# Rework of the start-up phase: five-slot weight staging, weight low parts shared between Vector and GpSimd, and a reordered opening for tiles 0 and 1

A Trainium2 kernel in raw Bass, reviewed for correctness before it was run.

## The reference

~~~python
import numpy as np
import jax
import jax.numpy as jnp
def _softmax(x, axis=-1):
    return jax.nn.softmax(x, axis=axis)
def _gelu(x):
    return jax.nn.gelu(x, approximate=True)
def _silu(x):
    return jax.nn.silu(x)
def _sigmoid(x):
    return jax.nn.sigmoid(x)
def _layernorm(x, axis=-1, eps=1e-05):
    m = jnp.mean(x, axis=axis, keepdims=True)
    v = jnp.var(x, axis=axis, keepdims=True)
    return (x - m) / jnp.sqrt(v + eps)
def _scatter_add(tgt, idx, src, axis=0):
    return tgt.at[idx].add(src)
def _segment_sum(src, seg, n):
    return jax.ops.segment_sum(src, seg, n)
kernel_name = 'mk_seq_postln_d1_jaxref_r4_f7f307'
def setup_inputs(seed: int=0):
    np.random.seed(seed)
    _w = jnp.asarray
    def _L0_attn_setup():
        import jax, jax.numpy as jnp
        import numpy as np
        N_HEAD = 16
        key = jax.random.key(seed)
        k1, k2, k3, k4, k5 = jax.random.split(key, 5)
        B, T, C = (8, 512, 256)
        hs = C // N_HEAD
        return {'ids': jax.random.normal(k1, (B, T, C), dtype=jnp.float32), 'qkv_w': jax.random.normal(k2, (3 * hs, C), dtype=jnp.float32) * C ** (-0.5), 'qkv_b': jax.random.normal(k3, (3 * hs,), dtype=jnp.float32) * 0.02, 'proj_w': jax.random.normal(k4, (C, C), dtype=jnp.float32) * C ** (-0.5), 'proj_b': jax.random.normal(k5, (C,), dtype=jnp.float32) * 0.02}
    _L0_attn_in = _L0_attn_setup()
    def _L0_ffn_setup():
        import jax, jax.numpy as jnp
        import numpy as np
        H_DIM, E_DIM = (256, 128)
        N_SHARED, N_ROUTED, TOP_K = (2, 16, 4)
        B, S = (4, 512)
        key = jax.random.key(seed)
        ks = jax.random.split(key, 6)
        sc = 1.0 / np.sqrt(H_DIM)
        ec = 1.0 / np.sqrt(E_DIM)
        return {'x': jax.random.normal(ks[0], (B, S, H_DIM), dtype=jnp.float32), 'shared_up': jax.random.uniform(ks[1], (N_SHARED, E_DIM, H_DIM), jnp.float32, -sc, sc), 'shared_down': jax.random.uniform(ks[2], (N_SHARED, H_DIM, E_DIM), jnp.float32, -ec, ec), 'routed_up': jax.random.uniform(ks[3], (N_ROUTED, E_DIM, H_DIM), jnp.float32, -sc, sc), 'routed_down': jax.random.uniform(ks[4], (N_ROUTED, H_DIM, E_DIM), jnp.float32, -ec, ec), 'router_w': jax.random.uniform(ks[5], (N_ROUTED, H_DIM), jnp.float32, -sc, sc)}
    _L0_ffn_in = _L0_ffn_setup()
    _d = {'L0_attn_ids': _L0_attn_in['ids'], 'L0_attn_qkv_w': _L0_attn_in['qkv_w'], 'L0_attn_qkv_b': _L0_attn_in['qkv_b'], 'L0_attn_proj_w': _L0_attn_in['proj_w'], 'L0_attn_proj_b': _L0_attn_in['proj_b'], 'L0_ffn_shared_up': _L0_ffn_in['shared_up'], 'L0_ffn_shared_down': _L0_ffn_in['shared_down'], 'L0_ffn_routed_up': _L0_ffn_in['routed_up'], 'L0_ffn_routed_down': _L0_ffn_in['routed_down'], 'L0_ffn_router_w': _L0_ffn_in['router_w']}
    _x0 = _d['L0_attn_ids']
    _d['L0_attn_ids'] = jax.random.normal(jax.random.fold_in(jax.random.key(seed), 1), (4, 2048, 256), dtype=_x0.dtype)
    del _x0
    return _d
def reference(L0_attn_ids, L0_attn_qkv_w, L0_attn_qkv_b, L0_attn_proj_w, L0_attn_proj_b, L0_ffn_shared_up, L0_ffn_shared_down, L0_ffn_routed_up, L0_ffn_routed_down, L0_ffn_router_w):
    def _L0_attn_ref(ids, qkv_w, qkv_b, proj_w, proj_b):
        import jax, jax.numpy as jnp
        import numpy as np
        N_HEAD = 16
        B, T, C = ids.shape
        hs = qkv_w.shape[0] // 3
        qkv = ids @ qkv_w.T + qkv_b
        q, k, v = jnp.split(qkv, 3, axis=-1)
        wei = jnp.einsum('btd,bsd->bts', q, k)
        tril = jnp.tril(jnp.ones((T, T), dtype=bool))
        wei = jnp.where(tril, wei, jnp.float32(0.0))
        out_h = jnp.einsum('bts,bsd->btd', wei, v)
        out = jnp.tile(out_h, (1, 1, N_HEAD))
        return out @ proj_w.T + proj_b
    def _L0_ffn_ref(x, shared_up, shared_down, routed_up, routed_down, router_w):
        import jax, jax.numpy as jnp
        import numpy as np
        H_DIM, E_DIM = (256, 128)
        N_SHARED, N_ROUTED, TOP_K = (2, 16, 4)
        B, S = (4, 512)
        b, s, h = x.shape
        xt = x.reshape(-1, h)
        up_s = jnp.einsum('th,seh->tse', xt, shared_up)
        shared = jnp.einsum('tse,she->th', jax.nn.gelu(up_s, approximate=False), shared_down)
        probs = jax.nn.softmax(xt @ router_w.T, axis=-1)
        topk_p, topk_i = jax.lax.top_k(probs, TOP_K)
        gate = jnp.zeros_like(probs).at[jnp.arange(xt.shape[0])[:, None], topk_i].add(topk_p)
        up_r = jnp.einsum('th,reh->tre', xt, routed_up)
        act = jax.nn.gelu(up_r, approximate=False) * gate[:, :, None]
        routed = jnp.einsum('tre,rhe->th', act, routed_down)
        return (shared + routed).reshape(b, s, h)
    x = L0_attn_ids
    x = _layernorm(x + _L0_attn_ref(x, L0_attn_qkv_w, L0_attn_qkv_b, L0_attn_proj_w, L0_attn_proj_b), axis=-1)
    x = _layernorm(x + _L0_ffn_ref(x, L0_ffn_shared_up, L0_ffn_shared_down, L0_ffn_routed_up, L0_ffn_routed_down, L0_ffn_router_w), axis=-1)
    return x
_drawn_inputs = setup_inputs
def setup_inputs(seed=0):
    import zlib
    import numpy as np
    out = dict(_drawn_inputs(seed))
    spreads = {}
    factors = {'L0_attn_proj_b': 200.0}
    for name, (base, spread) in spreads.items():
        noise = np.random.default_rng([zlib.crc32(name.encode()), seed]).standard_normal(out[name].shape)
        drawn = base * np.exp(spread * noise) if base else spread * noise
        out[name] = jnp.asarray(drawn.astype(out[name].dtype))
    for name, factor in factors.items():
        out[name] = (out[name] * factor).astype(out[name].dtype)
    return out
~~~

## The kernel before

This version passed the check below.

Parts that the change does not touch are left out, as marked.

~~~python
from contextlib import ExitStack
import concourse.bass as bass
from concourse import mybir
ALU = mybir.AluOpType
ACT = mybir.ActivationFunctionType
AX = mybir.AxisListType
F32 = mybir.dt.float32
F32R = mybir.dt.float32r
P = 128
B, SEQ, C = 4, 2048, 256
HS = 16
HEADS = C // HS
QD = 32
NQ = P // QD
NSH, NRT, TOPK = 2, 16, 4
NE = NSH + NRT
KH = C // P
T = 512
NCH = T // P
NT = B * SEQ // T
TPB = SEQ // T
LAG = 3
NUP = 3
RING = 6
GRP = 4
NG = NRT // GRP
PAD = 8 - TOPK
WCH = 3
OPEN = 2 * LAG
EPS = 1e-5
EULER = 2.718281828459045
def build(nc, x, xt, qkv_wt, qkv_b, proj_wt, proj_b, up_t, down_t, router_t, out):
    ctx = ExitStack()
    with ctx:
        def sb(name, shape, dt=F32):
            return ctx.enter_context(nc.sbuf_tensor(name, shape, dt))
        def bank(name):
            return ctx.enter_context(nc.psum_tensor(name, [P, 512], F32))
        def sem(name):
            return ctx.enter_context(nc.semaphore(name))
        up_hi, up_lo = (sb(n, [P, NE, KH, P], F32R) for n in ("up_hi", "up_lo"))
        dn_hi, dn_lo = (sb(n, [P, NE, C], F32R) for n in ("dn_hi", "dn_lo"))
        gates = sb("gates", [P, NRT, T])
        stage = gates[:, :, :].rearrange("p r t -> p (r t)")
        w_heads = stage[:, 4 * WCH * C:4 * WCH * C + HEADS * C].rearrange("d (n f) -> d n f", n=HEADS)
        x1t_hi, x1t_lo = (sb(n, [P, 2, KH, T], F32R) for n in ("x1t_hi", "x1t_lo"))
        h_gelu = sb("h_gelu", [P, NUP, T])
        h_hi, h_lo = (sb(n, [P, RING, T], F32R) for n in ("h_hi", "h_lo"))
        x_tok = sb("x_tok", [P, NCH, C])
        x_t = sb("x_t", [P, KH, T])
        x1_tok = sb("x1_tok", [P, 2, NCH, C])
        pre_ln = sb("pre_ln", [P, NCH, C])
        y_t = sb("y_t", [P, KH, T])
        out_tok = sb("out_tok", [P, NCH, C])
        w_rout = out_tok[:, 0, 0:KH * NRT].rearrange("p (k e) -> p k e", k=KH)
        w_qkv = sb("w_qkv", [P, KH, 3 * HS])
        b_qkv = sb("b_qkv", [P, 3 * HS])
        qkv = sb("qkv", [P, 3, NCH, NQ, QD])
# ... lines 59 to 67 left out
        keep = sb("keep", [HS, 2])
        rt_st = sb("rt_st", [P, KH, P], F32R)
        lg_t = sb("lg_t", [P, T])
        logits = sb("logits", [P, NCH, NRT])
# ... lines 72 to 76 left out
        probs = sb("probs", [P, NCH, NRT + PAD])
        top8 = sb("top8", [P, NCH, 8])
        chosen = sb("chosen", [P, NCH, 8])
        unchosen = sb("unchosen", [P, NCH, NRT + PAD])
        gate_tok = sb("gate_tok", [P, NCH, NRT])
        bearer = sb("bearer", [P, 1])
        gate_t = sb("gate_t", [NRT, T])
        gate_dram = nc.dram_tensor("gate_dram", [NRT, T], F32).ap()
        acc = [bank(f"acc{h}") for h in range(KH)]
        up_ps = [bank(f"up_ps{i}") for i in range(NUP)]
        m0, m1, m2 = (bank(f"m{i}") for i in range(3))
        xt_in, x_in, small_in, heads_in = sem("xt_in"), sem("x_in"), sem("small_in"), sem("heads_in")
        w_in = [sem(f"w_in{c}") for c in range(NE // WCH)]
        gate_out = sem("gate_out")
        gate_in = [sem(f"gate_in{g}") for g in range(NG)]
        out_dma = sem("out_dma")
        CONSTS, FIRST_CONSTS = 16, 4
        consts, w_hi_done, w_lo_done = sem("consts"), sem("w_hi_done"), sem("w_lo_done")
        heads_clear, wsum_done = sem("heads_clear"), sem("wsum_done")
        up_done = sem("up_done")
        down_done = sem("down_done")
        acc0_done = sem("acc0_done")
        qkv_ps, qkt_ps, ds_ps, scores_ps = sem("qkv_ps"), sem("qkt_ps"), sem("ds_ps"), sem("scores_ps")
        ot_ps, proj_ps, x1t_ps = sem("ot_ps"), sem("proj_ps"), sem("x1t_ps")
        lgt_ps, logits_ps = sem("lgt_ps"), sem("logits_ps")
        gatet_ps, back_ps = sem("gatet_ps"), sem("back_ps")
        gelu_done = sem("gelu_done")
        hi_done = sem("hi_done")
        qhi_done, khi_done, ohi_done = sem("qhi_done"), sem("khi_done"), sem("ohi_done")
        shi_done = sem("shi_done")
        acc0_out, gatet_done, lgt_done = sem("acc0_out"), sem("gatet_done"), sem("lgt_done")
        x1hi_done = sem("x1hi_done")
        gated = sem("gated")
        lo_done = sem("lo_done")
        qkv_done = sem("qkv_done")
        qk_split, s_split, o_split = sem("qk_split"), sem("s_split"), sem("o_split")
        masked, acc1_out = sem("masked"), sem("acc1_out")
        kept = sem("kept")
# ... lines 115 to 119 left out
        class Norm:
            def __init__(self, n):
# ... lines 122 to 136 left out
                self.rstd_done = sem(f"{n}_rstd_done")
                self.shift_done = sem(f"{n}_shift_done")
                self.done = sem(f"{n}_done")
        ln1, ln2 = Norm("ln1"), Norm("ln2")
        exp_done = sem("exp_done")
        x_v = x.rearrange("(n c p) f -> n p c f", p=P, c=NCH)
        out_v = out.rearrange("(n c p) f -> n p c f", p=P, c=NCH)
        tokens = [slice(c * P, (c + 1) * P) for c in range(NCH)]
        halves = tokens
        def wait(eng, s, count):
            if not isinstance(count, int) or count > 0:
                eng.wait_ge(s, count)
        def two_halves(ps):
            return ps[:, :].rearrange("p (c f) -> p c f", c=2)
        block = ctx.enter_context(nc.Block())
        @block.sync
        def _(sp):
            sp.dma_start(x_t[:, :, :], xt[0]).then_inc(xt_in, 16)
            sp.dma_start(w_qkv[:, :, :], qkv_wt).then_inc(small_in, 16)
            sp.dma_start(b_qkv[:, :], qkv_b.partition_broadcast(P)).then_inc(small_in, 16)
            sp.wait_ge(heads_clear, 1)
            for k in range(NQ):
                sp.dma_start(w_heads[k * QD:k * QD + HS], proj_wt).then_inc(heads_in, 16)
                sp.dma_start(w_heads[k * QD + HS:k * QD + HS + 1, 0, :], proj_b.rearrange("(a f) -> a f", a=1))\
                    .then_inc(heads_in, 16)
            sp.dma_start(w_rout, router_t).then_inc(out_dma, 16)
            sp.dma_start(x_tok[:, :, :], x_v[0]).then_inc(x_in, 16)
            def load_weights(c):
                n = WCH * C
                if c >= 2:
                    sp.wait_ge(w_lo_done, 3 + 2 * (c - 1))
                at = (c % 2) * 2 * n
                es = slice(c * WCH, (c + 1) * WCH)
                sp.dma_start(stage[:, at:at + n].rearrange("p (r k e) -> p r k e", r=WCH, k=KH),
                             up_t[:, es]).then_inc(w_in[c], 16)
                sp.dma_start(stage[:, at + n:at + 2 * n].rearrange("p (r f) -> p r f", r=WCH),
                             down_t[:, es]).then_inc(w_in[c], 16)
            def load_xt(p):
                wait(sp, qkv_ps, p)
                sp.dma_start(x_t[:, :, :], xt[p]).then_inc(xt_in, 16)
            def load_x(p):
                wait(sp, ln1.summed, 2 * p)
                sp.dma_start(x_tok[:, :, :], x_v[p]).then_inc(x_in, 16)
            def store(q):
                wait(sp, ln2.done, NCH * (q + 1))
                sp.dma_start(out_v[q], out_tok[:, :, :]).then_inc(out_dma, 16)
            def spread_gates(p):
                for g in range(NG):
                    wait(sp, gate_in[g], 16 * p)
                wait(sp, gatet_done, p + 1)
                sp.dma_start(gate_dram[:, :], gate_t[:, :]).then_inc(gate_out, 16)
                sp.wait_ge(gate_out, 16 * (p + 1))
                for g in range(NG):
                    wait(sp, gated, NRT * (p - 1) + GRP * (g + 1))
                    src = gate_dram[g * GRP:(g + 1) * GRP, :].rearrange("r t -> (r t)").partition_broadcast(P)
                    sp.dma_start(gates[:, g * GRP:(g + 1) * GRP, :].rearrange("p r t -> p (r t)"), src)\
                        .then_inc(gate_in[g], 16)
            for c in range(2):
                load_weights(c)
            load_xt(1)
            load_x(1)
            for c in range(2, NE // WCH):
                load_weights(c)
            sp.wait_ge(w_lo_done, 3 + 2 * (NE // WCH))
            spread_gates(0)
            load_xt(2)
            load_x(2)
            spread_gates(1)
            with sp.Fori(2, NT - 1) as i:
                load_xt(i + 1)
                store(i - 2)
                load_x(i + 1)
                spread_gates(i)
            store(NT - 3)
            spread_gates(NT - 1)
            store(NT - 2)
            store(NT - 1)
            sp.wait_ge(out_dma, 16 * (NT + 1))
        @block.gpsimd
        def _(pool):
            def zero(buf):
                return pool.memset(buf.bitcast(mybir.dt.uint32), 0)
            zero(qkv[:, :, :, :, :]).then_inc(consts, 1)
            zero(ident[:, :]).then_inc(consts, 1)
            pool.wait_ge(consts, 2)
            pool.memset(qkv[:, 0, :, :, HS:HS + 1], 1.0).then_inc(consts, 1)
            pool.affine_select(out=ident[:, :], in_=ident[:, :], compare_op=ALU.not_equal, fill=1.0,
                               base=0, pattern=[[-1, P]], channel_multiplier=1).then_inc(consts, 1)
            for buf in (keep[:, :], state[:, :, :], rt_st[:, :, :], one_st[:, :, :, :]):
                zero(buf).then_inc(consts, 1)
            for buf, value in ((causal[:, :], 1.0), (euler[:, :], EULER), (mhalf[:, :], -0.5),
                               (probs[:, :, :], -1.0), (chosen[:, :, :], -1.0)):
                pool.memset(buf, value).then_inc(consts, 1)
            pool.wait_ge(consts, 13)
            pool.affine_select(out=causal[:, :], in_=causal[:, :], compare_op=ALU.is_ge, fill=0.0,
                               base=0, pattern=[[1, P]], channel_multiplier=-1).then_inc(consts, 1)
            ones_at = one_st[:, :, :, :].rearrange("p c k j -> p (c k) j")
            pool.affine_select(out=ones_at, in_=ones_at, compare_op=ALU.not_equal, fill=1.0,
                               base=-HS * (2 * QD + 1), pattern=[[0, NCH * NQ], [1, QD]],
                               channel_multiplier=2 * QD).then_inc(consts, 1)
            pool.wait_ge(consts, CONSTS - 1)
            pool.tensor_copy(s_st[:, :, :, :], one_st[:, :, :, :]).then_inc(consts, 1)
            pool.wait_ge(heads_in, 2 * 16 * NQ)
            n = HEADS // 2
            while n >= 1:
                dst = w_heads[:, 0:n] if n > 1 else w_proj[:, :].unsqueeze(1)
                pool.tensor_tensor(dst, w_heads[:, 0:n], w_heads[:, n:2 * n], ALU.add).then_inc(wsum_done, 1)
                if n > 1:
                    pool.wait_ge(wsum_done, HEADS.bit_length() - n.bit_length())
                n //= 2
            def rstd(ln, n):
                wait(pool, ln.var_done, n + 1)
                pool.tensor_tensor(ln.rstd[:, :], ln.var[:, :], mhalf[:, :], ALU.pow).then_inc(ln.rstd_done, 1)
            def exps(p):
                wait(pool, shift_done, p + 1)
                pool.tensor_tensor(expd[:, :, :].rearrange("p c e -> p (c e)"), euler[:, :],
                                   shifted[:, :, :].rearrange("p c e -> p (c e)"), ALU.pow).then_inc(exp_done, 1)
            rstd(ln1, 0)
            rstd(ln1, 1)
            exps(1)
            with pool.Fori(2, NT) as i:
                rstd(ln2, i - 2)
                rstd(ln1, i)
                exps(i)
            rstd(ln2, NT - 2)
            rstd(ln2, NT - 1)
        @block.scalar
        def _(act):
            def front_qk(p):
                wait(act, qkt_ps, p + 1)
                act.activation(q_st[:, :], m1[:, :], ACT.Copy).then_inc(qhi_done, 1)
                act.activation(k_st[:, :], m2[:, :], ACT.Copy).then_inc(khi_done, 1)
            def front_state(p):
                wait(act, state_done, (NCH + 1) * (p + 1))
                for k in (0, 2):
                    act.activation(s_st[k * QD:k * QD + HS, :, :, 0:HS],
                                   state[:, 0:NCH, :].unsqueeze(2).to_broadcast([HS, NCH, NQ, HS]), ACT.Copy)\
                        .then_inc(shi_done, 1)
            def front_o(p):
                wait(act, ot_ps, p + 1)
                act.activation(o_st[:, :], m1[:, :], ACT.Copy).then_inc(ohi_done, 1)
            def front_lgt(p):
                wait(act, lgt_ps, p + 1)
                act.activation(lg_t[:, :], m1[:, :], ACT.Copy).then_inc(lgt_done, 1)
            def front_x1(p, par):
                wait(act, x1t_ps, p + 1)
                for h, ps in enumerate((m0, m2)):
                    act.activation(x1t_hi[:, par, h, :], ps[:, :], ACT.Copy).then_inc(x1hi_done, 1)
            def front_gate(p):
                wait(act, gatet_ps, p + 1)
                wait(act, gate_out, 16 * p)
                act.activation(gate_t[:, :], m1[0:NRT, :], ACT.Copy).then_inc(gatet_done, 1)
            def back_acc(q):
                wait(act, acc0_done, q + 1)
                act.activation(y_t[:, 0, :], acc[0][:, :], ACT.Copy).then_inc(acc0_out, 1)
            def high(t, u):
                g = NE * t + u
# ... lines 294 to 297 left out
                wait(act, down_done, g + 1 - RING)
                act.activation(h_hi[:, u % RING, :], h_gelu[:, u % NUP, :], ACT.Copy).then_inc(hi_done, 1)
            def gelu(t, u):
                wait(act, up_done, NE * t + u + 1)
                wait(act, lo_done, NE * t + u + 1 - NUP)
                act.activation(h_gelu[:, u % NUP, :], up_ps[u % NUP][:, :], ACT.Gelu).then_inc(gelu_done, 1)
            def tile(t, par, first=False, last=False):
                for u in range(OPEN if first else 0, NE):
                    if u > 0:
                        high(t, u - 1)
                    else:
                        high(t - 1, NE - 1)
                    gelu(t, u)
                    if u == 1 and not last:
                        front_qk(t + 1)
                    if u == LAG - 1 and not first:
                        back_acc(t - 1)
                    if u == 2 and not last:
                        front_state(t + 1)
                    if not last:
                        if u == 5:
                            front_o(t + 1)
                        if u == 9 and not first:
                            front_x1(t + 1, 1 - par)
                        if u == 10:
                            front_lgt(t + 1)
                        if u == 17:
                            front_gate(t + 1)
            act.wait_ge(out_dma, 16)
            act.wait_ge(consts, CONSTS)
            act.activation(rt_st[:, :, 0:NRT], w_rout, ACT.Copy).then_inc(w_hi_done, 1)
            front_qk(0)
            front_state(0)
            n = WCH * C
            def split(c):
                act.wait_ge(w_in[c], 32)
                at = (c % 2) * 2 * n
                es = slice(c * WCH, (c + 1) * WCH)
                act.activation(up_hi[:, es].rearrange("p r k e -> p (r k e)"), stage[:, at:at + n], ACT.Copy)\
                    .then_inc(w_hi_done, 1)
                act.activation(dn_hi[:, es].rearrange("p r f -> p (r f)"), stage[:, at + n:at + 2 * n], ACT.Copy)\
                    .then_inc(w_hi_done, 1)
            act.wait_ge(wsum_done, 4)
            act.activation(w_st[:, :], w_proj[:, :], ACT.Copy).then_inc(w_hi_done, 1)
            front_o(0)
            for c in range(2):
                split(c)
            front_x1(0, 0)
            front_lgt(0)
            split(2)
            act.wait_ge(shift_done, 1)
            act.activation(expd[:, :, :], shifted[:, :, :], ACT.Exp).then_inc(exp_done, 1)
            split(3)
            front_qk(1)
            front_state(1)
            split(4)
            gelu(0, 0)
            gelu(0, 1)
            front_o(1)
            high(0, 0)
            gelu(0, 2)
            high(0, 1)
            front_gate(0)
            split(5)
            gelu(0, 3)
            gelu(0, 4)
            front_x1(1, 1)
            high(0, 2)
            gelu(0, 5)
            high(0, 3)
            high(0, 4)
            tile(0, 0, first=True)
            with act.Fori(1, NT - 1, 2) as i:
                tile(i, 1)
                tile(i + 1, 0)
            tile(NT - 1, 1, last=True)
            high(NT - 1, NE - 1)
            back_acc(NT - 1)
        @block.tensor
        def _(pe):
            def front_qkv(p):
                wait(pe, xt_in, 16 * (p + 1))
                for c in range(NCH):
                    for h in range(KH):
                        mm = pe.matmul(m0[:, c * 3 * HS:(c + 1) * 3 * HS], x_t[:, h, tokens[c]], w_qkv[:, h, :],
                                       start=h == 0, stop=h == KH - 1)
                mm.then_inc(qkv_ps, 1)
            def front_qkt(p, first=False):
                wait(pe, qkv_done, 3 * (p + 1))
                if first:
                    wait(pe, logits_done, p)
                else:
                    wait(pe, gatet_done, p)
                for c in range(NCH):
                    pe.transpose(m1[:, tokens[c]], qkv[:, 0, c].rearrange("p k j -> p (k j)"), ident[:, :])
                    mm = pe.transpose(m2[:, tokens[c]], qkv[:, 1, c].rearrange("p k j -> p (k j)"), ident[:, :])
                mm.then_inc(qkt_ps, 1)
            def front_ds(p):
                for c in range(NCH):
                    mm = pe.matmul(m0[0:HS, c * HS:(c + 1) * HS], qkv[:, 1, c, 0, 0:HS], qkv[:, 2, c, 0, 0:HS],
                                   start=True, stop=True)
                mm.then_inc(ds_ps, 1)
            def front_scores(p):
                wait(pe, qk_split, 3 * (p + 1))
                for c in range(NCH):
                    mm = pe.matmul(m1[:, tokens[c]], k_st[:, tokens[c]], q_st[:, tokens[c]], start=True, stop=True)
                mm.then_inc(scores_ps, 1)
            def front_out(p):
# ... lines 406 to 408 left out
                for c in range(NCH):
                    pe.matmul(m1[:, tokens[c]], qkv[:, 2, c].rearrange("p k j -> p (k j)"), scores[:, c, :],
                              start=True, stop=False)
                    mm = pe.matmul(m1[:, tokens[c]], s_st[:, c].rearrange("p k j -> p (k j)"), q_st[:, tokens[c]],
                                   start=False, stop=True)
                mm.then_inc(ot_ps, 1)
            def front_proj(p):
                wait(pe, o_split, p + 1)
                wait(pe, ln2.summed, 2 * (p - 1))
                for c in range(NCH):
# ... lines 419 to 421 left out
            def front_x1t(p, par):
                wait(pe, ln1.done, NCH * (p + 1))
                for h in range(KH):
                    for c in range(NCH):
                        mm = pe.transpose((m0, m2)[h][:, tokens[c]], x1_tok[:, par, c, halves[h]], ident[:, :])
                mm.then_inc(x1t_ps, 1)
            def front_lgt(p, par):
                wait(pe, x1lo_done, KH * (p + 1))
                for h in range(KH):
                    for n, b in enumerate((x1t_hi, x1t_lo)):
                        mm = pe.matmul(m1[:, :], rt_st[:, h, :], b[:, par, h, :], start=h + n == 0, stop=h + n == KH)
                mm.then_inc(lgt_ps, 1)
            def front_logits(p):
# ... lines 435 to 437 left out
                mm.then_inc(logits_ps, 1)
            def front_gatet(p):
                wait(pe, gate_done, p + 1)
                for c in range(NCH):
                    mm = pe.transpose(m1[0:NRT, tokens[c]], gate_tok[:, c, :], ident[:, :])
                mm.then_inc(gatet_ps, 1)
            def back(q, last=False):
                wait(pe, acc0_out, q + 1)
                wait(pe, acc1_out, q + 1)
# ... lines 447 to 452 left out
                mm.then_inc(back_ps, 1)
            def up(t, u, par):
                if u == 0:
                    wait(pe, x1lo_done, KH * (t + 1))
                n = 0
                for h in range(KH):
                    for a, b in ((up_hi, x1t_hi), (up_hi, x1t_lo), (up_lo, x1t_hi)):
                        mm = pe.matmul(up_ps[u % NUP][:, :], a[:, u, h, :], b[:, par, h, :],
                                       start=n == 0, stop=n == 3 * KH - 1)
                        n += 1
                mm.then_inc(up_done, 1)
            def down(t, u):
                wait(pe, lo_done, NE * t + u + 1)
                if u == 0:
                    wait(pe, acc0_out, t)
                    wait(pe, acc1_out, t)
                for h in range(KH):
                    for n, (a, b) in enumerate(((dn_hi, h_hi), (dn_hi, h_lo), (dn_lo, h_hi))):
                        mm = pe.matmul(acc[h][:, :], a[:, u, halves[h]], b[:, u % RING, :],
                                       start=u == 0 and n == 0, stop=u == NE - 1 and n == 2)
                    if u == NE - 1 and h == 0:
                        mm.then_inc(acc0_done, 1)
                mm.then_inc(down_done, 1)
            def first_up(u):
                if u % WCH == 0:
                    pe.wait_ge(w_lo_done, 3 + 2 * (u // WCH + 1))
                if u >= NUP:
                    pe.wait_ge(gelu_done, u + 1 - NUP)
                up(0, u, 0)
            def opening():
                first_up(0)
                front_qkt(1, first=True)
                first_up(1)
                front_ds(1)
                front_scores(1)
                first_up(2)
                front_out(1)
                down(0, 0)
                first_up(3)
                pe.wait_ge(o_split, 2)
                front_gatet(0)
                front_proj(1)
                down(0, 1)
                first_up(4)
                front_x1t(1, 1)
                first_up(5)
                down(0, 2)
                pe.wait_ge(gatet_done, 1)
            def tile(t, par, first=False, last=False):
                for u in range(OPEN if first else 0, NE):
                    if first:
                        first_up(u)
                    else:
                        wait(pe, gelu_done, NE * t + u + 1 - NUP)
                        up(t, u, par)
                    p = t + 1
                    if not last:
                        if u == 0:
                            front_qkv(p)
                        if u == 1:
                            front_qkt(p)
                        if u == 2:
                            front_ds(p)
                        if u == 3:
                            front_scores(p)
                    if u == 4 and not first:
                        if not last:
                            wait(pe, state_done, (NCH + 1) * (p + 1))
# ... lines 521 to 530 left out
                    elif not first:
                        down(t - 1, NE + u - LAG)
                    if not last:
                        if u == 10:
# ... lines 535 to 537 left out
                        if u == 17:
                            front_gatet(p)
            pe.wait_ge(small_in, 32)
            front_qkv(0)
            pe.wait_ge(consts, FIRST_CONSTS)
            front_qkt(0)
            front_ds(0)
            front_scores(0)
            pe.wait_ge(consts, CONSTS)
            front_out(0)
            pe.wait_ge(w_lo_done, 3)
            front_proj(0)
            front_x1t(0, 0)
            front_lgt(0, 0)
            front_qkv(1)
            front_logits(0)
            opening()
            tile(0, 0, first=True)
            with pe.Fori(1, NT - 1, 2) as i:
                tile(i, 1)
                tile(i + 1, 0)
            tile(NT - 1, 1, last=True)
            for u in range(NE - LAG, NE):
                down(NT - 1, u)
            back(NT - 1, last=True)
        @block.vector
        def _(dve):
# ... lines 565 to 586 left out
            def normalise(ln, n, dst):
# ... lines 588 to 591 left out
                for c in range(NCH):
                    dve.tensor_scalar(dst[:, c, :], pre_ln[:, c, :], ln.rstd[:, c:c + 1], ln.shift[:, c:c + 1],
                                      ALU.mult, ALU.add).then_inc(ln.done, 1)
            def front_qkv(p):
                wait(dve, qkv_ps, p + 1)
                ps = m0[:, 0:NCH * 3 * HS].rearrange("p (c f) -> p c f", c=NCH)
# ... lines 598 to 603 left out
            def front_qk(p):
# ... lines 605 to 608 left out
                lo_part(k_st, m2, 3 * QD, P).then_inc(qk_split, 1)
            def lo_part(st, src, a, b):
                return dve.tensor_tensor(st[a:b, :], src[a:b, :], st[a:b, :].bitcast(F32), ALU.subtract)
            def front_o(p):
                wait(dve, ohi_done, p + 1)
                lo_part(o_st, m1, 2 * QD, P).then_inc(o_split, 1)
            def front_state(p, even):
                wait(dve, ds_ps, p + 1)
# ... lines 617 to 629 left out
                for k in (1, 3):
                    dve.tensor_tensor(s_st[k * QD:k * QD + HS, :, :, 0:HS],
                                      state[:, 0:NCH, :].unsqueeze(2).to_broadcast([HS, NCH, NQ, HS]),
                                      s_st[0:HS, :, :, 0:HS].bitcast(F32), ALU.subtract).then_inc(s_split, 1)
                if even:
                    dve.tensor_scalar(keep[:, 1:2], keep[:, 0:1], -1.0, 1.0, ALU.mult, ALU.add).then_inc(kept, 1)
# ... lines 636 to 641 left out
            def front_norm(p):
                wait(dve, proj_ps, p + 1)
                wait(dve, x_in, 16 * (p + 1))
                wait(dve, ln2.done, NCH * (p - 1))
                norm(ln1, p, (m0, m2), x_tok)
            def front_x1lo(p, par):
                for h, ps in enumerate((m0, m2)):
                    wait(dve, x1hi_done, KH * p + h + 1)
                    dve.tensor_tensor(x1t_lo[:, par, h, :], ps[:, :], x1t_hi[:, par, h, :].bitcast(F32), ALU.subtract)\
                        .then_inc(x1lo_done, 1)
            def router_shift(p):
                wait(dve, logits_ps, p + 1)
                ps = m1[:, :].rearrange("p (c k j) -> p c j k", c=NCH, k=NQ)
                dve.tensor_reduce(logits[:, :, :], ps[:, :, 0:NRT, 0:2], AX.X, ALU.add).then_inc(logits_done, 1)
                wait(dve, logits_done, p + 1)
                dve.tensor_reduce(lmax[:, :], logits[:, :, :], AX.X, ALU.max).then_inc(lmax_done, 1)
                wait(dve, lmax_done, p + 1)
                dve.tensor_tensor(shifted[:, :, :], logits[:, :, :],
                                  lmax[:, :].unsqueeze(2).to_broadcast([P, NCH, NRT]), ALU.subtract)\
                    .then_inc(shift_done, 1)
            def router_gate(p):
                wait(dve, exp_done, p + 1)
                dve.tensor_reduce(lsum[:, :], expd[:, :, :], AX.X, ALU.add).then_inc(lsum_done, 1)
# ... lines 665 to 682 left out
            def back_acc(q):
                wait(dve, down_done, NE * (q + 1))
                dve.tensor_copy(y_t[:, 1, :], acc[1][:, :]).then_inc(acc1_out, 1)
            def back_norm(q, par, last=False):
                wait(dve, back_ps, q + 1)
                wait(dve, ln1.done, NCH * (q + 2) if not last else NCH * NT)
                norm(ln2, q, (m0, m2), x1_tok[:, par])
            def back_out(q):
                wait(dve, out_dma, 16 * (q + 1))
                normalise(ln2, q, out_tok)
            def low(t, u):
                wait(dve, hi_done, NE * t + u + 1)
                dve.tensor_tensor(h_lo[:, u % RING, :], h_gelu[:, u % NUP, :], h_hi[:, u % RING, :].bitcast(F32),
                                       ALU.subtract).then_inc(lo_done, 1)
            def gate(t, u):
                r = u - NSH
                if r % GRP == 0:
                    wait(dve, gate_in[r // GRP], 16 * (t + 1))
                wait(dve, gelu_done, NE * t + u + 1)
                dve.tensor_tensor(h_gelu[:, u % NUP, :], h_gelu[:, u % NUP, :], gates[:, r, :], ALU.mult)\
                    .then_inc(gated, 1)
            def tile(t, par, first=False, last=False):
                for u in range(OPEN if first else 0, NE):
                    if u > 0:
# ... lines 707 to 720 left out
                    if not last:
                        if u == 2:
                            front_state(p, even=par == 1)
                        if u == 3:
                            front_mask(p)
                    if not first:
                        if u == 4:
                            back_norm(t - 1, 1 - par, last)
                    if u == 5 and not last:
                        front_o(p)
                    if u == 5 and not first:
                        back_out(t - 1)
                    if not last:
                        if u == 6 and not first:
                            front_norm(p)
                        if u == 7 and not first:
                            normalise(ln1, p, x1_tok[:, 1 - par])
                        if u == 9 and not first:
                            front_x1lo(p, 1 - par)
                        if u == 11:
                            router_shift(p)
                        if u == 16:
                            router_gate(p)
            n = WCH * C
            def split(c):
                at = (c % 2) * 2 * n
                es = slice(c * WCH, (c + 1) * WCH)
                for k, (hi, lo, axes) in enumerate(((up_hi, up_lo, "p r k e -> p (r k e)"),
                                                    (dn_hi, dn_lo, "p r f -> p (r f)"))):
                    dve.wait_ge(w_hi_done, 2 + 2 * c + k + 1)
                    dve.tensor_tensor(lo[:, es].rearrange(axes), stage[:, at + k * n:at + (k + 1) * n],
                                      hi[:, es].rearrange(axes).bitcast(F32), ALU.subtract).then_inc(w_lo_done, 1)
            dve.memset(w_heads, 0.0).then_inc(heads_clear, 1)
            dve.wait_ge(small_in, 32)
            dve.wait_ge(consts, FIRST_CONSTS)
            front_qkv(0)
            dve.wait_ge(w_hi_done, 1)
            dve.tensor_tensor(rt_st[:, :, QD:QD + NRT], w_rout, rt_st[:, :, 0:NRT].bitcast(F32), ALU.subtract)\
                .then_inc(w_lo_done, 1)
            front_qk(0)
            dve.wait_ge(consts, CONSTS)
            front_state(0, even=True)
            front_mask(0)
            dve.wait_ge(w_hi_done, 2)
            lo_part(w_st, w_proj, QD, 2 * QD).then_inc(w_lo_done, 1)
            lo_part(w_st, w_proj, 3 * QD, P).then_inc(w_lo_done, 1)
            front_o(0)
            front_norm(0)
            normalise(ln1, 0, x1_tok[:, 0])
            split(0)
            front_x1lo(0, 0)
            split(1)
            router_shift(0)
            front_qkv(1)
            router_gate(0)
            split(2)
            front_qk(1)
            front_state(1, even=False)
            split(3)
            front_mask(1)
            low(0, 0)
            front_o(1)
            low(0, 1)
            split(4)
            front_norm(1)
            split(5)
            normalise(ln1, 1, x1_tok[:, 1])
            front_x1lo(1, 1)
            gate(0, 2)
            low(0, 2)
            gate(0, 3)
            low(0, 3)
            gate(0, 4)
            low(0, 4)
            gate(0, 5)
            tile(0, 0, first=True)
            with dve.Fori(1, NT - 1, 2) as i:
                tile(i, 1)
                tile(i + 1, 0)
            tile(NT - 1, 1, last=True)
            low(NT - 1, NE - 1)
            back_acc(NT - 1)
            back_norm(NT - 1, 1, last=True)
            back_out(NT - 1)
def kernel(L0_attn_ids, L0_attn_qkv_w, L0_attn_qkv_b, L0_attn_proj_w, L0_attn_proj_b, L0_ffn_shared_up,
# ... lines 806 to 827 left out
    args = [nc.dram_tensor(name, a.shape, F32, kind="ExternalInput").ap() for name, a in arrays.items()]
    out = nc.dram_tensor("out", (B * SEQ, C), F32, kind="ExternalOutput").ap()
# ... lines 830 to 833 left out
~~~

## The change

The change shortens the start of the kernel. Expert weights are staged in five slots of the `gates` buffer instead of two, so most chunks load without waiting for a slot. GpSimd computes the low parts of the last three chunks while Vector computes the first three. The openings on the Scalar, Tensor and Vector engines are reordered so that tile 0's router gates are ready early and tile 1's attention front overlaps the first expert matmuls.

~~~diff
--- before.py
+++ after.py
@@ -25,8 +25,12 @@
 GRP = 4
 NG = NRT // GRP
 PAD = 8 - TOPK
 WCH = 3
+NWC = NE // WCH
+CHUNK = 2 * WCH * C
+PWC = 3
+NSTAGE = 5
 OPEN = 2 * LAG
 EPS = 1e-5
 EULER = 2.718281828459045
 def build(nc, x, xt, qkv_wt, qkv_b, proj_wt, proj_b, up_t, down_t, router_t, out):
@@ -41,9 +45,9 @@
         up_hi, up_lo = (sb(n, [P, NE, KH, P], F32R) for n in ("up_hi", "up_lo"))
         dn_hi, dn_lo = (sb(n, [P, NE, C], F32R) for n in ("dn_hi", "dn_lo"))
         gates = sb("gates", [P, NRT, T])
         stage = gates[:, :, :].rearrange("p r t -> p (r t)")
-        w_heads = stage[:, 4 * WCH * C:4 * WCH * C + HEADS * C].rearrange("d (n f) -> d n f", n=HEADS)
+        w_heads = stage[:, 2 * CHUNK:2 * CHUNK + HEADS * C].rearrange("d (n f) -> d n f", n=HEADS)
         x1t_hi, x1t_lo = (sb(n, [P, 2, KH, T], F32R) for n in ("x1t_hi", "x1t_lo"))
         h_gelu = sb("h_gelu", [P, NUP, T])
         h_hi, h_lo = (sb(n, [P, RING, T], F32R) for n in ("h_hi", "h_lo"))
         x_tok = sb("x_tok", [P, NCH, C])
@@ -85,14 +89,15 @@
         acc = [bank(f"acc{h}") for h in range(KH)]
         up_ps = [bank(f"up_ps{i}") for i in range(NUP)]
         m0, m1, m2 = (bank(f"m{i}") for i in range(3))
         xt_in, x_in, small_in, heads_in = sem("xt_in"), sem("x_in"), sem("small_in"), sem("heads_in")
-        w_in = [sem(f"w_in{c}") for c in range(NE // WCH)]
+        w_in = [sem(f"w_in{c}") for c in range(NWC)]
         gate_out = sem("gate_out")
         gate_in = [sem(f"gate_in{g}") for g in range(NG)]
         out_dma = sem("out_dma")
         CONSTS, FIRST_CONSTS = 16, 4
         consts, w_hi_done, w_lo_done = sem("consts"), sem("w_hi_done"), sem("w_lo_done")
+        w_lo_pool = sem("w_lo_pool")
         heads_clear, wsum_done = sem("heads_clear"), sem("wsum_done")
         up_done = sem("up_done")
         down_done = sem("down_done")
         acc0_done = sem("acc0_done")
@@ -145,8 +150,18 @@
         halves = tokens
         def wait(eng, s, count):
             if not isinstance(count, int) or count > 0:
                 eng.wait_ge(s, count)
+        def staged(c, k):
+            at = c % NSTAGE * CHUNK + k * CHUNK // 2
+            return stage[:, at:at + CHUNK // 2]
+        def chunk(c, up, down):
+            es = slice(c * WCH, (c + 1) * WCH)
+            return up[:, es].rearrange("p r k e -> p (r k e)"), down[:, es].rearrange("p r f -> p (r f)")
+        def split_low(eng, c, done):
+            for k, (hi, lo) in enumerate(zip(chunk(c, up_hi, dn_hi), chunk(c, up_lo, dn_lo))):
+                eng.wait_ge(w_hi_done, 2 + 2 * c + k + 1)
+                eng.tensor_tensor(lo, staged(c, k), hi.bitcast(F32), ALU.subtract).then_inc(done, 1)
         def two_halves(ps):
             return ps[:, :].rearrange("p (c f) -> p c f", c=2)
         block = ctx.enter_context(nc.Block())
         @block.sync
@@ -161,17 +176,10 @@
                     .then_inc(heads_in, 16)
             sp.dma_start(w_rout, router_t).then_inc(out_dma, 16)
             sp.dma_start(x_tok[:, :, :], x_v[0]).then_inc(x_in, 16)
             def load_weights(c):
-                n = WCH * C
-                if c >= 2:
-                    sp.wait_ge(w_lo_done, 3 + 2 * (c - 1))
-                at = (c % 2) * 2 * n
-                es = slice(c * WCH, (c + 1) * WCH)
-                sp.dma_start(stage[:, at:at + n].rearrange("p (r k e) -> p r k e", r=WCH, k=KH),
-                             up_t[:, es]).then_inc(w_in[c], 16)
-                sp.dma_start(stage[:, at + n:at + 2 * n].rearrange("p (r f) -> p r f", r=WCH),
-                             down_t[:, es]).then_inc(w_in[c], 16)
+                for k, (src, axes) in enumerate(((up_t, "p r k e -> p (r k e)"), (down_t, "p r f -> p (r f)"))):
+                    sp.dma_start(staged(c, k), src[:, c * WCH:(c + 1) * WCH].rearrange(axes)).then_inc(w_in[c], 16)
             def load_xt(p):
                 wait(sp, qkv_ps, p)
                 sp.dma_start(x_t[:, :, :], xt[p]).then_inc(xt_in, 16)
             def load_x(p):
@@ -193,14 +201,18 @@
                         .then_inc(gate_in[g], 16)
             for c in range(2):
                 load_weights(c)
             load_xt(1)
+            sp.wait_ge(wsum_done, 4)
+            for c in range(2, NSTAGE):
+                load_weights(c)
             load_x(1)
-            for c in range(2, NE // WCH):
-                load_weights(c)
-            sp.wait_ge(w_lo_done, 3 + 2 * (NE // WCH))
+            sp.wait_ge(w_lo_done, 3 + 2)
+            load_weights(NSTAGE)
+            load_xt(2)
+            sp.wait_ge(w_lo_done, 3 + 2 * (NWC - PWC))
+            sp.wait_ge(w_lo_pool, 2 * PWC)
             spread_gates(0)
-            load_xt(2)
             load_x(2)
             spread_gates(1)
             with sp.Fori(2, NT - 1) as i:
                 load_xt(i + 1)
@@ -251,8 +263,10 @@
                 wait(pool, shift_done, p + 1)
                 pool.tensor_tensor(expd[:, :, :].rearrange("p c e -> p (c e)"), euler[:, :],
                                    shifted[:, :, :].rearrange("p c e -> p (c e)"), ALU.pow).then_inc(exp_done, 1)
             rstd(ln1, 0)
+            for c in range(NWC - PWC, NWC):
+                split_low(pool, c, w_lo_pool)
             rstd(ln1, 1)
             exps(1)
             with pool.Fori(2, NT) as i:
                 rstd(ln2, i - 2)
@@ -327,39 +341,32 @@
             act.wait_ge(consts, CONSTS)
             act.activation(rt_st[:, :, 0:NRT], w_rout, ACT.Copy).then_inc(w_hi_done, 1)
             front_qk(0)
             front_state(0)
-            n = WCH * C
             def split(c):
                 act.wait_ge(w_in[c], 32)
-                at = (c % 2) * 2 * n
-                es = slice(c * WCH, (c + 1) * WCH)
-                act.activation(up_hi[:, es].rearrange("p r k e -> p (r k e)"), stage[:, at:at + n], ACT.Copy)\
-                    .then_inc(w_hi_done, 1)
-                act.activation(dn_hi[:, es].rearrange("p r f -> p (r f)"), stage[:, at + n:at + 2 * n], ACT.Copy)\
-                    .then_inc(w_hi_done, 1)
+                for k, hi in enumerate(chunk(c, up_hi, dn_hi)):
+                    act.activation(hi, staged(c, k), ACT.Copy).then_inc(w_hi_done, 1)
             act.wait_ge(wsum_done, 4)
             act.activation(w_st[:, :], w_proj[:, :], ACT.Copy).then_inc(w_hi_done, 1)
             front_o(0)
-            for c in range(2):
+            for c in range(4):
                 split(c)
             front_x1(0, 0)
             front_lgt(0)
-            split(2)
+            split(4)
             act.wait_ge(shift_done, 1)
             act.activation(expd[:, :, :], shifted[:, :, :], ACT.Exp).then_inc(exp_done, 1)
-            split(3)
+            split(5)
+            front_gate(0)
+            gelu(0, 0)
+            gelu(0, 1)
             front_qk(1)
             front_state(1)
-            split(4)
-            gelu(0, 0)
-            gelu(0, 1)
             front_o(1)
             high(0, 0)
             gelu(0, 2)
             high(0, 1)
-            front_gate(0)
-            split(5)
             gelu(0, 3)
             gelu(0, 4)
             front_x1(1, 1)
             high(0, 2)
@@ -381,14 +388,11 @@
                     for h in range(KH):
                         mm = pe.matmul(m0[:, c * 3 * HS:(c + 1) * 3 * HS], x_t[:, h, tokens[c]], w_qkv[:, h, :],
                                        start=h == 0, stop=h == KH - 1)
                 mm.then_inc(qkv_ps, 1)
-            def front_qkt(p, first=False):
+            def front_qkt(p):
                 wait(pe, qkv_done, 3 * (p + 1))
-                if first:
-                    wait(pe, logits_done, p)
-                else:
-                    wait(pe, gatet_done, p)
+                wait(pe, gatet_done, p)
                 for c in range(NCH):
                     pe.transpose(m1[:, tokens[c]], qkv[:, 0, c].rearrange("p k j -> p (k j)"), ident[:, :])
                     mm = pe.transpose(m2[:, tokens[c]], qkv[:, 1, c].rearrange("p k j -> p (k j)"), ident[:, :])
                 mm.then_inc(qkt_ps, 1)
@@ -473,32 +477,36 @@
                     if u == NE - 1 and h == 0:
                         mm.then_inc(acc0_done, 1)
                 mm.then_inc(down_done, 1)
             def first_up(u):
+                c = u // WCH
                 if u % WCH == 0:
-                    pe.wait_ge(w_lo_done, 3 + 2 * (u // WCH + 1))
+                    if c < NWC - PWC:
+                        pe.wait_ge(w_lo_done, 3 + 2 * (c + 1))
+                    else:
+                        pe.wait_ge(w_lo_pool, 2 * (c + 1 - (NWC - PWC)))
                 if u >= NUP:
                     pe.wait_ge(gelu_done, u + 1 - NUP)
                 up(0, u, 0)
             def opening():
                 first_up(0)
-                front_qkt(1, first=True)
+                front_qkv(1)
                 first_up(1)
+                pe.wait_ge(logits_done, 1)
+                front_gatet(0)
                 front_ds(1)
+                front_qkt(1)
                 front_scores(1)
                 first_up(2)
                 front_out(1)
                 down(0, 0)
                 first_up(3)
-                pe.wait_ge(o_split, 2)
-                front_gatet(0)
                 front_proj(1)
                 down(0, 1)
                 first_up(4)
                 front_x1t(1, 1)
                 first_up(5)
                 down(0, 2)
-                pe.wait_ge(gatet_done, 1)
             def tile(t, par, first=False, last=False):
                 for u in range(OPEN if first else 0, NE):
                     if first:
                         first_up(u)
@@ -548,9 +556,8 @@
             pe.wait_ge(w_lo_done, 3)
             front_proj(0)
             front_x1t(0, 0)
             front_lgt(0, 0)
-            front_qkv(1)
             front_logits(0)
             opening()
             tile(0, 0, first=True)
             with pe.Fori(1, NT - 1, 2) as i:
@@ -740,17 +747,8 @@
                         if u == 11:
                             router_shift(p)
                         if u == 16:
                             router_gate(p)
-            n = WCH * C
-            def split(c):
-                at = (c % 2) * 2 * n
-                es = slice(c * WCH, (c + 1) * WCH)
-                for k, (hi, lo, axes) in enumerate(((up_hi, up_lo, "p r k e -> p (r k e)"),
-                                                    (dn_hi, dn_lo, "p r f -> p (r f)"))):
-                    dve.wait_ge(w_hi_done, 2 + 2 * c + k + 1)
-                    dve.tensor_tensor(lo[:, es].rearrange(axes), stage[:, at + k * n:at + (k + 1) * n],
-                                      hi[:, es].rearrange(axes).bitcast(F32), ALU.subtract).then_inc(w_lo_done, 1)
             dve.memset(w_heads, 0.0).then_inc(heads_clear, 1)
             dve.wait_ge(small_in, 32)
             dve.wait_ge(consts, FIRST_CONSTS)
             front_qkv(0)
@@ -766,25 +764,22 @@
             lo_part(w_st, w_proj, 3 * QD, P).then_inc(w_lo_done, 1)
             front_o(0)
             front_norm(0)
             normalise(ln1, 0, x1_tok[:, 0])
-            split(0)
+            split_low(dve, 0, w_lo_done)
             front_x1lo(0, 0)
-            split(1)
+            for c in range(1, NWC - PWC):
+                split_low(dve, c, w_lo_done)
             router_shift(0)
+            router_gate(0)
             front_qkv(1)
-            router_gate(0)
-            split(2)
             front_qk(1)
             front_state(1, even=False)
-            split(3)
+            low(0, 0)
             front_mask(1)
-            low(0, 0)
+            low(0, 1)
             front_o(1)
-            low(0, 1)
-            split(4)
             front_norm(1)
-            split(5)
             normalise(ln1, 1, x1_tok[:, 1])
             front_x1lo(1, 1)
             gate(0, 2)
             low(0, 2)
~~~

## The check

The check is the build for the chip, then a run in the instruction-level simulator with its race detector on. The run must end, and the outputs must be finite and agree with the reference within bounds. The ways it can end:

A. it passes
B. a data race: two accesses to the same memory (SBUF, PSUM or DRAM) that nothing orders, a PSUM bank conflict among them
C. a semaphore race: a wait that different increments can meet, or an increment or clear that is not ordered with a wait and can change what the wait sees
D. deadlock or hang: instructions wait on each other for ever, whether the build finds the cycle, the simulator stops, or the run times out
E. NaN or inf turns up in an output or on the way
F. wrong values: finite, but they differ from the reference by more than the check allows
G. a read of memory that was never written or still holds another tile's data, or an access out of bounds
H. the build refuses the kernel: no space, an operand or instruction that the hardware rules do not allow, or a check of the builder such as low-precision accumulation
I. the chip stops the program with an error

## The review, before the run

**Staging buffer.** `stage` holds 16 × 512 = 8192 floats and five slots use 5 × 1536 = 7680, so it fits. `w_heads` covers 3072 to 7168, which is slots 2 to 4. Chunks 0 and 1 stay below 3072. Chunks 2 to 4 follow `sp.wait_ge(wsum_done, 4)`, and Pool makes exactly four sums (n = 8, 4, 2, 1). Chunk 5 reuses slot 0 after `w_lo_done` reaches 5, which is one `rt_st`, two `w_st` and chunk 0's two. DVE had itself waited for ACT's high parts. Safe.

**Gates over the stage.** `spread_gates(0)` waits for `w_lo_done` 3 + 2·3 = 9 and `w_lo_pool` 6. Together they cover every reader of the stage. Safe.

**Split counts.** `w_hi_done` reaches 2 + 2c + k + 1 in the order in which ACT issues the splits, and its last value is 14. `first_up` waits for 5, 7 and 9 on `w_lo_done`, then 2, 4 and 6 on `w_lo_pool`. Safe.

**Pool.** `rstd(ln1, 0)` precedes the splits, so ACT's `front_x1(0, 0)` is not held behind them. A subtract on GpSimd writing F32R is new, but Pool already writes F32R tiles with `tensor_copy`, and no PSUM operand is involved. Small build risk.

**m1.** `front_gatet(0)` follows `logits_done` 1. `front_qkt(1)` waits for `gatet_done` 1, by which time ACT has read m1. Safe.

**m0 and qkv in `opening()`.** This deserves the least trust. The new order is `front_qkv(1)`, `first_up(1)`, `pe.wait_ge(logits_done, 1)`, `front_gatet(0)`, `front_ds(1)`, `front_qkt(1)`.

`front_ds` contains no wait. It reads `qkv[:, 1, c, 0, 0:HS]` and `qkv[:, 2, c, 0, 0:HS]` and writes `m0[0:HS, ...]`. It used to follow `front_qkt(1)`, whose `wait(pe, qkv_done, 3 * (p + 1))` ordered it after DVE's copy out of m0. That wait, for 6, now comes one call too late.

The waits PE has passed by then do not help. `logits_done` 1 comes from `router_shift(0)` and `gate_done` 1 from `router_gate(0)`. DVE now runs both before its own `front_qkv(1)`. So DVE reads m0 and writes tile 1's `qkv` with nothing ordering that against PE, which reads `qkv` and overwrites columns 0 to 63 of m0 on partitions 0 to 15.

The overlap is real in time as well. DVE enters `front_qkv(1)` right after the `gate_done` that releases PE, and PE has only four transposes before `front_ds(1)`. This is a race in SBUF and in one PSUM bank. The Trainium skill's PSUM page says a Tensor write and a Vector read of the same bank and quadrant collide even at different columns.

**A second fault, later in time.** DVE now runs `low(0, 0)` before `front_mask(1)`. `low(0, 0)` waits for `hi_done` 1 from ACT's `high(0, 0)`. ACT places that after `front_o(1)`, which waits for `ot_ps` 2 from PE's `front_out(1)`.

`front_out(1)` consumes `scores`. Its wait lines are not shown, but it must wait for the mask, since the earlier version passed. The mask sits behind `low(0, 0)`, so the cycle closes: DVE, ACT, PE, DVE. If the race did not stop the run, it would hang there.

**Order of the two.** DVE's `front_state(1)` waits for `ds_ps` 2 and precedes `low(0, 0)`. Both racing accesses therefore execute before the cycle can form. A detector that checks accesses as they run reports the race first. One that reports only after the run ends would let the hang win.

**The rest.** Semaphores each have a single incrementing engine, or DMAs guarded by a full count. `xt_in` has one load in flight at a time. The DMA shapes are merged views of the same contiguous rows. Numerics are unchanged: the same high and low split.

Chances: A 2%, B 66%, C 2%, D 25%, E 0.5%, F 2%, G 0.5%, H 1.5%, I 0.5%.

Forecast: B

## The result

The version failed with a data race.

~~~text
PsumBankConflict: PSUM bank conflict (core 0): DVE READ(m0) and the earlier PE WRITE(m0) both use PSUM bank 5, partitions 0-31, and nothing orders them: the earlier instruction is PE instruction #80 and engine DVE is only synchronized with PE instructions through #66. Two engines may not access one 2048-byte PSUM bank within the same 32-partition quadrant at the same time, reads included and whether or not their bytes overlap (here partitions 0-15 on PE and 0-127 on DVE): the bank is one single-ported RAM per partition and the hardware does not arbitrate. On trn2 the NEFF runs to completion and NRT reports TRAINIUM_NC_ERROR_TYPE_PSUM_COLLISION (NRT_EXEC_COMPLETED_WITH_ERR, code 1004), a colliding read can return corrupted data and a colliding Activation or DVE write is mostly dropped; measured for every pairing of a PE write, an Activation read or write and a DVE read or write in one block, clean across quadrants and across banks. Order the two with a semaphore wait, or put them on different banks. (neuron-cc's scheduler fences such pairs, in a pass concourse does not run; Tile serializes the accesses to each PSUM bank.)
Prior Instruction I-1078 :  PE Matmult out=[dt.float32@m0_set+48:[[512, 16], [1, 16]]] in=[dt.float32@qkv_set+1408:[[1536, 128], [1, 16]], dt.float32@qkv_set+896:[[1536, 128], [1, 16]]] start_tensor_calc=True stop_tensor_calc=True tile_size=(128, 32) tile_position=(0, 0)  update:S[ds_ps]++1
Current Instruction I-2557 : DVE TensorTensor wait:S[qkv_ps]>=2 out=[dt.float32@qkv_set:[[1536, 128], [32, 16], [1, 16]]] in=[dt.float32@m0_set:[[512, 128], [48, 4], [0, 4], [1, 16]], dt.float32@b_qkv_set:[[48, 128], [0, 4], [0, 4], [1, 16]]] op=AluOpType.add  update:S[qkv_done]++1
~~~

## The repair

A later version passed the same check. Against the failing version:

~~~diff
--- before.py
+++ after.py
@@ -355,23 +355,23 @@
             front_lgt(0)
             split(4)
             act.wait_ge(shift_done, 1)
             act.activation(expd[:, :, :], shifted[:, :, :], ACT.Exp).then_inc(exp_done, 1)
             split(5)
             front_gate(0)
             gelu(0, 0)
             gelu(0, 1)
             front_qk(1)
+            high(0, 0)
             front_state(1)
+            high(0, 1)
+            gelu(0, 2)
             front_o(1)
-            high(0, 0)
-            gelu(0, 2)
-            high(0, 1)
             gelu(0, 3)
             gelu(0, 4)
             front_x1(1, 1)
             high(0, 2)
             gelu(0, 5)
             high(0, 3)
             high(0, 4)
             tile(0, 0, first=True)
             with act.Fori(1, NT - 1, 2) as i:
@@ -487,20 +487,20 @@
                 if u >= NUP:
                     pe.wait_ge(gelu_done, u + 1 - NUP)
                 up(0, u, 0)
             def opening():
                 first_up(0)
                 front_qkv(1)
                 first_up(1)
                 pe.wait_ge(logits_done, 1)
                 front_gatet(0)
+                front_qkt(1)
                 front_ds(1)
-                front_qkt(1)
                 front_scores(1)
                 first_up(2)
                 front_out(1)
                 down(0, 0)
                 first_up(3)
                 front_proj(1)
                 down(0, 1)
                 first_up(4)
                 front_x1t(1, 1)
@@ -768,20 +768,20 @@
             split_low(dve, 0, w_lo_done)
             front_x1lo(0, 0)
             for c in range(1, NWC - PWC):
                 split_low(dve, c, w_lo_done)
             router_shift(0)
             router_gate(0)
             front_qkv(1)
             front_qk(1)
             front_state(1, even=False)
+            front_mask(1)
             low(0, 0)
-            front_mask(1)
             low(0, 1)
             front_o(1)
             front_norm(1)
             normalise(ln1, 1, x1_tok[:, 1])
             front_x1lo(1, 1)
             gate(0, 2)
             low(0, 2)
             gate(0, 3)
             low(0, 3)
~~~

## Which parts matter

Each of these was run through the same check:

- only the part of the repair at lines 364 to 368 (from `front_state(1)`) of the failing version: failed with a data race, as before
- only the part of the repair at lines 496 to 497 (from `front_ds(1)`) of the failing version: deadlocked ("DeadlockException: Deadlock detected! / simulate(): machine quiescent with 15 timeline(s) still parked — deadlock: /   core 0 I-1102: parked on SemWait { wait: SyncWait { sync_type: semaphore, id: 152, ant_name: Some("masked"), wait_mode: sem_ge_imm, wait_value: Some(2), wait_reg: None }, receive_overhead_ns: 12 }")
- only the part of the repair at lines 777 to 778 (from `low(0, 0)`) of the failing version: failed with a data race, as before
- the repair without its part at lines 364 to 368 (from `front_state(1)`) of the failing version: passed the check
- the repair without its part at lines 496 to 497 (from `front_ds(1)`) of the failing version: failed with a data race, as before
- the repair without its part at lines 777 to 778 (from `low(0, 0)`) of the failing version: passed the check

## Why

**The race.** In the failing version `opening()` on PE runs `front_qkv(1)`, `first_up(1)`, `pe.wait_ge(logits_done, 1)`, `front_gatet(0)`, `front_ds(1)`, then `front_qkt(1)`. `front_ds` has no wait of its own. It reads tile 1's `qkv` and writes `m0[0:HS, c * HS:(c + 1) * HS]`, while `m0` still holds the projection that DVE's `front_qkv(1)` must read.

In the earlier version the line that ordered it after that read was `wait(pe, qkv_done, 3 * (p + 1))`, in `front_qkt`. With p = 1 it waits for 6. The change moved it one call too late.

`logits_done` and `gate_done` cannot stand in for it. DVE runs `router_shift(0)` and `router_gate(0)` before its own `front_qkv(1)`.

**The message.** The PE matmul writes 16 columns of `m0` from column 48 and increments `ds_ps`, so it is the c = 3 matmul of a `front_ds`. The DVE instruction waits for `qkv_ps` 2, so it belongs to `front_qkv(1)`. `front_ds(0)` precedes PE's `front_qkv(1)` and would be covered by that wait, so the matmul is from `front_ds(1)`.

The tool's numbers fit a count of matmuls and transposes. If #66 is the last matmul of `front_qkv(1)`, then `first_up(1)` adds 6, `front_gatet(0)` adds 4 and `front_ds(1)` adds 4, which makes #80.

The bank conflict is not the whole harm. PE had already written columns 0 to 63 on partitions 0 to 15 before DVE read them. `front_ds(1)` also read `qkv` before DVE's write of tile 1 had been ordered ahead of it.

**A second fault behind it.** On DVE, `low(0, 0)` stands before `front_mask(1)`, and it waits for `hi_done` 1. On ACT, `high(0, 0)`, which gives that count, stands after `front_o(1)`, which waits for `ot_ps` 2. On PE, `front_out(1)` gives that count; its wait lines are left out above, but it consumes `scores`. `front_mask(1)`, which must supply the mask, stands on DVE behind `low(0, 0)`. DVE therefore waits for ACT, ACT for PE, and PE for DVE.

The earlier version also ran `front_o(1)` before `high(0, 0)` on ACT, but DVE ran `front_mask(1)` first. The DVE swap closed the cycle. The run of the PE part alone shows it: the race is gone and an instruction is parked on `masked` with `wait_value: Some(2)`.

**What the repair does.** Putting `front_qkt(1)` before `front_ds(1)` removes the race. It is a cure, because the wait for 6 now stands between DVE's last `qkv_done` increment for tile 1 and the first matmul of `front_ds(1)` into `m0`. Without this part the race stayed.

The repair can break the deadlock with either of two moves. ACT can run `high(0, 0)` before `front_o(1)`, or DVE can run `front_mask(1)` before `low(0, 0)`. The repair passed with the ACT part left out and passed with the DVE part left out, so each part suffices with the PE part and neither is needed beside the other. Neither touches the race: each alone still failed with it.

On ACT, only moving `high(0, 0)` ahead of `front_o(1)` bears on the cycle. The new places of `high(0, 1)` and `gelu(0, 2)` play no part in this argument, and moving `high(0, 0)` by itself was not run.

**Not settled.** The parked instruction's engine is not printed. Neither is the full message of the runs that failed "as before".

## On a chip

Yes. The Trainium skill's PSUM page says a TensorE write and a VectorE read of one bank and quadrant at the same time end in status 1004 with wrong data read, and by the code an unordered `front_ds(1)` can also overwrite `m0` and read a stale `qkv` even when the two do not overlap in time. By the semaphore order in the code the second fault would hang the chip as well; neither was run on one.

## The review in hindsight

The review was right on the letter and on both faults. The deciding step was to look for a wait inside `front_ds`, find none, and ask which earlier call had supplied it: "That wait, for 6, now comes one call too late." It then checked the waits PE has passed by then, `logits_done` and `gate_done`, instead of taking them as a replacement, and saw that DVE produces both before its own `front_qkv(1)`.

It also traced the cycle through `low(0, 0)`, `front_o(1)` and the mask, which the run of the PE part alone confirmed by its wait on `masked`. It placed the race first because DVE's `front_state(1)` needs `ds_ps` 2 before `low(0, 0)` is reached, and the result agrees. The result shows no flaw that bears on the forecast. One side remark is inexact by the code: `exp_done` is incremented by both ACT and GpSimd, so not every semaphore has a single incrementing engine.

## What to carry to other kernels

When calls are reordered on one engine, list the helpers that contain no wait and name the earlier call whose wait they relied on. A semaphore already passed says nothing about what its engine does after the increment, so find the increment's place in the producer's new order. After swapping work on one engine, follow each wait through the other engines' program order for a cycle, and go on looking after the first fault, since here a deadlock lay behind the race. Guard PSUM by bank and quadrant, not by columns.
